# A change to a kernel

A Trainium2 kernel in raw Bass. Each change is traced through the code before it is run; then its result is given, and at the end why.

## The inputs

The reference program's inputs, by name, type and shape:

~~~text
x: float32 [6250, 256]
src: int32 [106250]
dst: int32 [106250]
L0_gnn_W_gcn: float32 [256, 64]
L0_gnn_b_gcn: float32 [64]
L0_gnn_W_out: float32 [64, 256]
L0_gnn_b_out: float32 [256]
L0_mix_w_qkv: float32 [256, 768]
L0_mix_b_qkv: float32 [768]
L0_mix_kln_g: float32 [32]
L0_mix_kln_b: float32 [32]
L0_mix_vln_g: float32 [32]
L0_mix_vln_b: float32 [32]
L0_mix_w1: float32 [256, 256]
L0_mix_b1: float32 [256]
L0_mix_w2: float32 [256, 256]
L0_mix_b2: float32 [256]
L0_ffn_Wr: float32 [256, 8]
L0_ffn_br: float32 [8]
L0_ffn_W1: float32 [8, 256, 256]
L0_ffn_b1: float32 [8, 256]
L0_ffn_g1: float32 [8, 256]
L0_ffn_be1: float32 [8, 256]
L0_ffn_m1: float32 [8, 256]
L0_ffn_v1: float32 [8, 256]
L0_ffn_W2: float32 [8, 256, 256]
L0_ffn_b2: float32 [8, 256]
L0_ffn_g2: float32 [8, 256]
L0_ffn_be2: float32 [8, 256]
L0_ffn_m2: float32 [8, 256]
L0_ffn_v2: float32 [8, 256]
L0_ffn_Wo: float32 [8, 256, 256]
L0_ffn_bo: float32 [8, 256]
L1_gnn_W: float32 [256, 256]
L1_gnn_att_src: float32 [8, 32]
L1_gnn_att_dst: float32 [8, 32]
L1_gnn_bias: float32 [256]
L1_mix_w_qkv: float32 [256, 1536]
L1_mix_w_out: float32 [512, 256]
L1_mix_b_out: float32 [256]
L1_ffn_W_gat: float32 [256, 16]
L1_ffn_att_src: float32 [4, 4]
L1_ffn_att_dst: float32 [4, 4]
L1_ffn_b_gat: float32 [16]
L1_ffn_ln_gamma: float32 [16]
L1_ffn_ln_beta: float32 [16]
L1_ffn_W1: float32 [4, 256, 512]
L1_ffn_b1: float32 [4, 512]
L1_ffn_W2: float32 [4, 512, 256]
L1_ffn_b2: float32 [4, 256]
L1_ffn_edge_index: int32 [2, 131072]
~~~

## The kernel

This version passes the check below. Parts that the changes do not touch are left out, as marked.

~~~python
from contextlib import ExitStack
import concourse.bass as bass
from concourse import mybir
F32 = mybir.dt.float32
BF16 = mybir.dt.bfloat16
I32 = mybir.dt.int32
U32 = mybir.dt.uint32
ALU = mybir.AluOpType
ACT = mybir.ActivationFunctionType
AXX = mybir.AxisListType.X
ENG = mybir.EngineType
P = 128
N = 6250
D = 256
C = D // P
W = -(-N // P)
# ... lines 17 to 21 left out
assert W % TPI == 0 and HALF <= 512
HEADS = 8
HC0 = 32
HC1 = 64
GCN = 64
GH, GC = 8, 32
GROW = GH * GC + GH
E0, E1 = 8, 4
HID1 = 512
FH, FC = 4, 4
FROW = FH * FC + FH
LN_EPS = 1e-5
BN_EPS = 1e-3
GE = 50000 * 2 + N
GB = 832
# ... lines 37 to 43 stand in the diff
GSLOTS = -(-(GB + W - 1) // TURN) * TURN
FSLOTS = -(-(FB + W - 1) // TURN) * TURN
assert GB * P >= GE
class Phase:
    def __init__(self, nc, tag):
        self.nc, self.tag, self.ctx, self.sems = nc, tag, ExitStack(), []
    def __enter__(self):
        return self
    def __exit__(self, *a):
        if self.sems:
            self.nc.clear_and_free_semaphores(self.sems)
            self.nc.all_engine_barrier()
        self.ctx.close()
    def sb(self, name, shape, dt=F32):
        return self.ctx.enter_context(self.nc.sbuf_tensor(f"{self.tag}_{name}", shape, dt))
    def ps(self, name, shape, dt=F32):
        return self.ctx.enter_context(self.nc.psum_tensor(f"{self.tag}_{name}", shape, dt))
    def sem(self, name):
        self.sems.append(self.nc.alloc_semaphore(f"{self.tag}_{name}"))
        return self.sems[-1]
class Steps:
    def __init__(self, eng, sem, start=0):
        self.eng, self.sem, self.n = eng, sem, start
    def then(self, ins):
        ins.then_inc(self.sem, 1)
        self.n += 1
        self.eng.wait_ge(self.sem, self.n)
# ... lines 71 to 74 left out
def constants(nc, R):
    with Phase(nc, "cst") as f:
        made = f.sem("made")
        row_i = f.sb("row_i", [P, P], I32)
        with nc.Block() as block:
            @block.gpsimd
            def _(g):
                st = Steps(g, made)
                st.then(g.memset(R.ident[:, :], 0.0))
                st.then(g.affine_select(out=R.ident[:, :], in_=R.ident[:, :], compare_op=ALU.not_equal, fill=1.0,
                                        base=0, pattern=[[-1, P]], channel_multiplier=1))
                st.then(g.iota(row_i[:, :], pattern=[[1, P]], base=0, channel_multiplier=0))
# ... lines 87 to 91 left out
def place_edges(nc, R, A):
    with Phase(nc, "pos") as f:
# ... lines 94 to 98 left out
        one = f.sb("one", [P, FB])
# ... lines 100 to 107 left out
        loaded, tri_made, step, counted, summed = (f.sem(n) for n in ("loaded", "tri", "step", "counted", "summed"))
        with nc.Block() as block:
# ... lines 110 to 125 left out
            def _(v):
# ... lines 127 to 131 left out
                for w in range(W + 1):
                    ins = v.tensor_scalar(junk[:, :], win[:, :], float(w), None, ALU.is_equal, ALU.add,
                                          accum_out=tot[:, w:w + 1])
                    st.then(ins)
                v.sem_inc(counted, 1)
# ... lines 137 to 147 left out
def degrees(nc, R, A):
    BAT = 16
    TURNS = GB // (2 * BAT)
    with Phase(nc, "deg") as f:
# ... lines 152 to 164 left out
        loaded, step, hot, used, zeroed, counted, summed, rooted = (
            f.sem(n) for n in ("loaded", "step", "hot", "used", "zeroed", "counted", "summed", "rooted"))
        std = f.sb("std", [P, W])
        with nc.Block() as block:
# ... lines 169 to 173 left out
            def _(v):
# ... lines 175 to 182 left out
                with v.Fori(0, TURNS) as i:
                    for g in range(2):
                        v.wait_ge(used, 2 * i)
                        col = (2 * i + g) * BAT
                        v.tensor_tensor(ohlo[:, g], R.iota[:, :].unsqueeze(1).to_broadcast([P, BAT, P]),
                                        lo[:, bass.ds(col, BAT)].unsqueeze(2).to_broadcast([P, BAT, P]),
                                        ALU.is_equal).then_inc(hot, 1)
                        v.tensor_tensor(ohhi[:, g], R.iota[:, 0:W].unsqueeze(1).to_broadcast([P, BAT, W]),
                                        hi[:, bass.ds(col, BAT)].unsqueeze(2).to_broadcast([P, BAT, W]),
                                        ALU.is_equal).then_inc(hot, 1)
# ... lines 193 to 195 left out
                v.sem_inc(counted, 1)
# ... lines 197 to 199 left out
                v.sem_inc(counted, 1)
# ... lines 201 to 207 left out
            def _(t):
                t.wait_ge(zeroed, 1)
                t.matmul(deg[:, 0:W], zero[:, :], zero[:, 0:W], start=True, stop=False, skip_group_check=True)
                with t.Fori(0, TURNS) as i:
                    for g in range(2):
                        t.wait_ge(hot, 4 * i + 2 * g + 2)
# ... lines 214 to 219 left out
def slot_tables(nc, R, tag, start, rec, nblocks, nslots, src_ix, dst_rel, wtab, wnext):
    J = -(-nslots // P)
    with Phase(nc, tag) as f:
# ... lines 223 to 237 left out
        made, step, tabbed, gathered, split, turned, put, wout, win_done = (
            f.sem(n) for n in ("made", "step", "tabbed", "gathered", "split", "turned", "put", "wout", "win_done"))
        gath = [f.sem(f"gath{j}") for j in range(J)]
        with nc.Block() as block:
            @block.gpsimd
            def _(g):
                g.iota(slot_i[:, :], pattern=[[P, J]], base=0, channel_multiplier=1).then_inc(made, 1)
                g.iota(iw[:, :], pattern=[[1, W]], base=0, channel_multiplier=0).then_inc(made, 1)
                g.wait_ge(tabbed, 1)
                for j in range(J):
                    g.indirect_dma_start(edge[:, j].rearrange("p e k -> p (e k)"), None, rec,
                                         bass.IndirectOffsetOnAxis(blk_i[:, j:j + 1], 0)).then_inc(gath[j], 16)
            @block.vector
            def _(v):
# ... lines 252 to 257 left out
                st.then(v.tensor_tensor(cmp[:, :, :], sf[:, 1:W].unsqueeze(1).to_broadcast([P, J, W - 1]),
                                        slot[:, :].unsqueeze(2).to_broadcast([P, J, W - 1]), ALU.is_le))
                st.then(v.tensor_reduce(win[:, :], cmp[:, :, :], AXX, ALU.add))
                st.then(v.tensor_tensor(blk[:, :], slot[:, :], win[:, :], ALU.subtract))
# ... lines 262 to 265 left out
                v.sem_inc(tabbed, 1)
                for j in range(J):
                    v.wait_ge(gath[j], 16)
                    v.tensor_scalar(srcf[:, j], edge[:, j, :, 0], float(N - 1), None, ALU.min).then_inc(split, 1)
                    v.tensor_scalar(dstf[:, j], edge[:, j, :, 1], off[:, j:j + 1], None,
                                    ALU.subtract).then_inc(split, 1)
                for j in range(J):
                    v.wait_ge(turned, j + 1)
                    v.tensor_copy(src_ix[:, j * P:(j + 1) * P], pt[:, 2 * (j % 2), 0:P]).then_inc(put, 1)
                    v.tensor_copy(dst_rel[:, j * P:(j + 1) * P], pt[:, 2 * (j % 2) + 1, 0:P]).then_inc(put, 1)
            @block.tensor
            def _(t):
                for j in range(J):
                    t.wait_ge(split, 2 * (j + 1))
                    if j >= 2:
                        t.wait_ge(put, 2 * (j - 1))
                    t.transpose(pt[:, 2 * (j % 2), 0:P], srcf[:, j], R.ident[:, :])
                    t.transpose(pt[:, 2 * (j % 2) + 1, 0:P], dstf[:, j], R.ident[:, :]).then_inc(turned, 1)
            @block.sync
            def _(s):
                s.wait_ge(tabbed, 1)
                with nc.allow_non_contiguous_dma(reason="one number per slot, once"):
# ... lines 288 to 294 stand in the diff
        self.R = R
        self.stats = f.sb("stats", [P, TPI, 6])
        self.mv = f.sb("mv", [P, TPI, 2])
        self.var = f.sb("var", [P, TPI])
        self.std = f.sb("std", [P, TPI])
        self.rstd = f.sb("rstd", [P, TPI])
        self.xn = f.sb("xn", [P, TPI, D])
        self.xt = f.sb("xt", [P, TPI, C, P])
        self.pt = f.ps("pt", [P, 2, 512])
        self.s_stat, self.s_mv, self.s_var, self.s_std, self.s_rstd = (
            f.sem(n) for n in ("stat", "mv", "var", "std", "rstd"))
        self.s_seen = f.sem("seen")
        self.s_xn, self.s_tp, self.s_xt, self.s_xr = (f.sem(n) for n in ("xn", "tp", "xt", "xr"))
    def vector(self, v, i):
        R = self.R
        for j in range(TPI):
            v.bn_stats(self.stats[:, j], R.X[:, bass.ds(TPI * i + j, 1), :].rearrange("p a d -> p (a d)")).then_inc(self.s_stat, 1)
        v.wait_ge(self.s_stat, TPI * i + TPI)
        v.sem_inc(self.s_seen, 1)
# ... lines 314 to 320 left out
        v.wait_ge(self.s_tp, TPI * i)
        for j in range(TPI):
            v.tensor_scalar(self.xn[:, j], R.X[:, bass.ds(TPI * i + j, 1), :].rearrange("p a d -> p (a d)"),
                            self.mv[:, j, 0:1], self.rstd[:, j:j + 1], ALU.subtract, ALU.mult).then_inc(self.s_xn, 1)
# ... lines 325 to 327 left out
    def scalar_copy(self, a, i, j):
        a.wait_ge(self.s_tp, TPI * i + j + 1)
        src = self.pt[:, j % 2, 0:C * P].rearrange("p (c t) -> p c t", c=C)
        a.activation(self.xt[:, j], src, ACT.Copy).then_inc(self.s_xt, 1)
        a.activation(self.R.XT[:, :, bass.ds((TPI * i + j) * P, P)], src, ACT.Copy).then_inc(self.s_xr, 1)
    def tensor(self, t, i, j):
        t.wait_ge(self.s_xn, TPI * i + j + 1)
        t.wait_ge(self.s_xr, TPI * i + (j - 1 if j >= 2 else 0))
        for c in range(C):
            mm = t.transpose(self.pt[:, j % 2, c * P:(c + 1) * P], self.xn[:, j, c * P:(c + 1) * P], self.R.ident[:, :])
        mm.then_inc(self.s_tp, 1)
def kv_phase(nc, R, A, L):
# ... lines 340 to 348 left out
    with Phase(nc, f"kv{L}") as f:
# ... lines 350 to 372 left out
        s_w, s_st, s_z, s_ready, s_x = (f.sem(n) for n in ("w", "st", "z", "ready", "x"))
        s_kvp, s_kc, s_sq, s_red, s_ve, s_sd, s_r2, s_rm = (
            f.sem(n) for n in ("kvp", "kc", "sq", "red", "ve", "sd", "r2", "rm"))
        s_k1, s_k2, s_k3, s_kv, s_ep, s_ec, s_tab, s_tab_d, s_out, s_acc, s_gm = (
            f.sem(n) for n in ("k1", "k2", "k3", "kv", "ep", "ec", "tab", "tabd", "out", "acc", "gm"))
        s_xa = f.sem("xa")
        s_kdone = s_k3 if first else s_k1
        loads = 6 if first else 4
        with nc.Block() as block:
            @block.sync
            def _(s):
                s.dma_start(wkv[:, :, :], rows(wkv_d)).then_inc(s_w, 16)
                s.dma_start(wext[:, :, 0:ext_d.shape[1]], rows(ext_d)).then_inc(s_w, 16)
                if first:
# ... lines 387 to 390 left out
                    s.wait_ge(s_z, 2)
# ... lines 392 to 412 left out
            def _(v):
                st = Steps(v, s_st)
                v.memset(zero[:, :], 0.0).then_inc(s_z, 1)
                if first:
                    v.memset(R.X[:, W - 1, :], 0.0).then_inc(s_z, 1)
# ... lines 418 to 443 left out
                v.sem_inc(s_ready, 1)
                with v.Fori(0, ITER) as i:
# ... lines 446 to 485 left out
                    else:
                        v.tensor_copy(tabt[:, :, :], ext[:, :, 0:TAB]).then_inc(s_tab, 1)
                        v.tensor_copy(R.adst[:, bass.ds(TPI * i, TPI), :], ext[:, :, TAB:EXT]).then_inc(s_tab_d, 1)
# ... lines 489 to 492 left out
                v.wait_ge(s_acc, 1)
                v.tensor_copy(R.kvsum[:, 0:PAIRS * P], pacc[:, 0:PAIRS * P])
            def evac(a, i, j):
                a.wait_ge(s_ep, TPI * i + j + 1)
                a.activation(ext[:, j], pext[:, 0:EXT], ACT.Copy).then_inc(s_ec, 1)
# ... lines 498 to 518 left out
            def _(t):
                t.wait_ge(s_z, 1)
# ... lines 521 to 550 left out
                t.sem_inc(s_acc, 1)
# ... lines 552 to 559 left out
def fold0(nc, R, A):
    with Phase(nc, "fold0") as f:
# ... lines 562 to 572 left out
        loaded, made, step, masked, mixed, copied, folded = (
            f.sem(n) for n in ("loaded", "made", "step", "masked", "mixed", "copied", "folded"))
        with nc.Block() as block:
# ... lines 576 to 585 left out
            def _(v):
# ... lines 587 to 597 left out
                v.sem_inc(copied, 1)
# ... lines 599 to 603 left out
            def _(t):
# ... lines 605 to 611 left out
                t.wait_ge(copied, 1)
# ... lines 613 to 621 left out
def fold1(nc, R, A):
    K = HEADS * HC1 // P
    with Phase(nc, "fold1") as f:
# ... lines 625 to 627 left out
        wout = f.sb("wout", [P, K, D])
# ... lines 629 to 631 left out
        loaded, made, masked, mixed, copied, folded, red = (
            f.sem(n) for n in ("loaded", "made", "masked", "mixed", "copied", "folded", "red"))
        with nc.Block() as block:
            @block.sync
            def _(s):
                s.dma_start(wqt[:, :, :], rows(A.m1_wqt)).then_inc(loaded, 16)
                s.dma_start(wout[:, :, :], rows(A.m1_wout)).then_inc(loaded, 16)
            @block.gpsimd
            def _(g):
                block_mask(g, Steps(g, made), diag, HC1)
                g.partition_all_reduce(R.gmaxa[:, :], R.gmax[:, :], P, bass.bass_isa.ReduceOp.max).then_inc(red, 1)
            @block.vector
            def _(v):
# ... lines 645 to 649 left out
                v.tensor_copy(m1[:, :, :], pm[:, :, 0:D]).then_inc(copied, 1)
# ... lines 651 to 653 left out
            def _(t):
# ... lines 655 to 659 left out
                t.wait_ge(copied, 1)
# ... lines 661 to 667 left out
def mixer0(nc, R, A):
    with Phase(nc, "mix0") as f:
# ... lines 670 to 673 left out
        po = f.ps("po", [P, 2, 512])
        s_w, s_h, s_g, s_o, s_a, s_free = (f.sem(n) for n in ("w", "h", "g", "o", "a", "free"))
        with nc.Block() as block:
# ... lines 677 to 681 left out
            def _(t):
                t.wait_ge(s_w, 32)
                with t.Fori(0, ITER) as i:
                    t.wait_ge(s_g, 4 * i)
                    for fb in range(C):
                        for h in range(2):
                            for c in range(C):
                                mm = t.matmul(ph[:, 2 * fb + h, 0:HALF], R.weff[:, c, fb * P:(fb + 1) * P],
                                              R.XT[:, c, bass.ds(i * TOK + h * HALF, HALF)], start=(c == 0),
# ... lines 691 to 693 left out
                    for j in range(TPI):
                        t.wait_ge(s_a, TPI * i + (j - 1 if j >= 2 else 0))
                        t.matmul(po[:, j % 2, 0:D], R.ones[0:1, :], b2[0:1, :], start=True, stop=False)
                        for c in range(C):
                            mm = t.matmul(po[:, j % 2, 0:D], hid[:, c, j * P:(j + 1) * P], w2[:, c, :], start=False,
# ... lines 699 to 707 left out
                            a.activation(hid[:, fb, h * HALF:(h + 1) * HALF], ph[:, 2 * fb + h, 0:HALF], ACT.Gelu,
                                         bias=R.beff[:, fb:fb + 1]).then_inc(s_g, 1)
            @block.vector
            def _(v):
                with v.Fori(0, ITER) as i:
                    for j in range(TPI):
                        v.wait_ge(s_o, TPI * i + j + 1)
                        xj = xtile(R, TPI * i + j)
                        v.tensor_tensor(xj, xj, po[:, j % 2, 0:D], ALU.add).then_inc(s_a, 1)
def edges(nc, R, tag, table, nslots, src_ix, dst_rel, wtab, wnext, acc, heads=0, width=0, adst=None, gmax=None):
    F = acc.shape[2]
    FEAT = heads * width
    ROW = table.shape[1]
    Q = nslots // TURN
# ... lines 722 to 732 stand in the diff
            z = f.sb("z", [P, GROUP, heads])
            lz = f.sb("lz", [P, GROUP, heads])
# ... lines 735 to 851 stand in the diff
                        if heads:
                            t.wait_ge(s_msg, q + 1)
# ... lines 854 to 870 stand in the diff
        z = f.sb("z", [P, W, heads])
        zm = f.sb("zm", [P, W, heads])
        s_in, s_st, s_go, s_ex = (f.sem(n) for n in ("in", "st", "go", "ex"))
        with nc.Block() as block:
            @block.sync
            def _(s):
                s.dma_start(acc[:, :, :], table.rearrange("(t p) d -> p t d", p=P)).then_inc(s_in, 16)
            @block.vector
            def _(v):
                st = Steps(v, s_st)
                st.then(v.tensor_tensor(zm[:, :, :], adst[:, :, :], gmax[:, :].unsqueeze(1).to_broadcast([P, W, heads]),
                                        ALU.add))
                st.then(v.scalar_tensor_tensor(zm[:, :, :], zm[:, :, :], 0.2, zm[:, :, :], ALU.mult, ALU.max))
                v.wait_ge(s_in, 16)
                st.then(v.tensor_tensor(z[:, :, :], acc[:, :, FEAT:FEAT + heads], adst[:, :, :], ALU.add))
                st.then(v.scalar_tensor_tensor(z[:, :, :], z[:, :, :], 0.2, z[:, :, :], ALU.mult, ALU.max))
                st.then(v.tensor_tensor(z[:, :, :], z[:, :, :], zm[:, :, :], ALU.subtract))
                v.sem_inc(s_go, 1)
                v.wait_ge(s_ex, 1)
                a4 = acc[:, :, 0:FEAT].rearrange("p t (h c) -> p t h c", h=heads)
                v.tensor_tensor(a4, a4, acc[:, :, FEAT:FEAT + heads].unsqueeze(3).to_broadcast([P, W, heads, width]),
                                ALU.mult)
            @block.scalar
            def _(a):
                a.wait_ge(s_go, 1)
                a.activation(acc[:, :, FEAT:FEAT + heads], z[:, :, :], ACT.Exp).then_inc(s_ex, 1)
# ... lines 897 to 901 left out
def gcn_finish(nc, R, A):
    with Phase(nc, "gcnf") as f:
        wout = f.sb("wout", [GCN + 1, D])
# ... lines 905 to 908 left out
        pt = f.ps("pt", [P, 2, 512])
        po = f.ps("po", [P, 2, 512])
        s_w, s_st, s_sq, s_rt, s_ready, s_h, s_t, s_c, s_o, s_a, s_m = (
            f.sem(n) for n in ("w", "st", "sq", "rt", "ready", "h", "t", "c", "o", "a", "m"))
        with nc.Block() as block:
            @block.sync
            def _(s):
                s.dma_start(wout[0:GCN, :], A.gcn_wout).then_inc(s_w, 16)
                s.dma_start(wout[GCN:GCN + 1, :], A.gcn_bout).then_inc(s_w, 16)
                s.dma_start(bg[:, :], spread(A.gcn_b)).then_inc(s_w, 16)
            @block.vector
            def _(v):
                st = Steps(v, s_st)
                st.then(v.tensor_scalar(nd[:, :], R.gcn[:, :, GCN], 1.0, None, ALU.max))
                v.sem_inc(s_sq, 1)
# ... lines 924 to 930 left out
                with v.Fori(0, ITER) as i:
# ... lines 932 to 934 left out
                    for j in range(TPI):
                        v.wait_ge(s_o, TPI * i + j + 1)
                        xj = xtile(R, TPI * i + j)
                        v.tensor_tensor(xj, xj, po[:, j % 2, 0:D], ALU.add).then_inc(s_a, 1)
            @block.scalar
            def _(a):
                a.wait_ge(s_sq, 1)
                a.activation(nd[:, :], nd[:, :], ACT.Sqrt).then_inc(s_rt, 1)
                with a.Fori(0, ITER) as i:
                    a.wait_ge(s_o, TPI * i)
                    for j in range(TPI):
                        a.wait_ge(s_t, TPI * i + j + 1)
                        a.activation(ht[:, j], pt[0:GCN + 1, j % 2, 0:P], ACT.Copy).then_inc(s_c, 1)
            @block.tensor
            def _(t):
                t.wait_ge(s_w, 48)
                t.wait_ge(s_m, 1)
                with t.Fori(0, ITER) as i:
                    t.wait_ge(s_h, i + 1)
                    for j in range(TPI):
                        t.wait_ge(s_c, TPI * i + (j - 1 if j >= 2 else 0))
                        t.transpose(pt[0:GCN + 1, j % 2, 0:P], h[:, j], R.ident[:, :]).then_inc(s_t, 1)
                        t.wait_ge(s_c, TPI * i + j + 1)
                        t.wait_ge(s_a, TPI * i + (j - 1 if j >= 2 else 0))
                        t.matmul(po[:, j % 2, 0:D], ht[:, j], wout[:, :], start=True, stop=True).then_inc(s_o, 1)
def gates0(nc, R, A):
    with Phase(nc, "gate0") as f:
# ... lines 962 to 970 left out
        po = f.ps("po", [P, 2, 512])
        s_w, s_l, s_m, s_e, s_gt, s_gc, s_o, s_a, s_xr, s_c = (
            f.sem(n) for n in ("w", "l", "m", "e", "gt", "gc", "o", "a", "xr2", "c"))
        s_g = [f.sem(f"g{k}") for k in range(5)]
        with nc.Block() as block:
# ... lines 976 to 981 left out
            def _(v):
                v.wait_ge(s_w, 48)
                with v.Fori(0, ITER) as i:
                    nm.vector(v, i)
                    v.wait_ge(s_l, TPI * i + TPI)
                    v.tensor_tensor(lg[:, :, :], pl[:, 0:TPI * E0].rearrange("p (t e) -> p t e", e=E0),
                                    br[:, :].unsqueeze(1).to_broadcast([P, TPI, E0]), ALU.add).then_inc(s_g[0], 1)
# ... lines 989 to 991 left out
                    v.tensor_tensor(lg[:, :, :], lg[:, :, :], mx[:, :].unsqueeze(2).to_broadcast([P, TPI, E0]),
                                    ALU.subtract).then_inc(s_m, 1)
# ... lines 994 to 998 left out
                    v.tensor_tensor(R.gate[:, bass.ds(TPI * i, TPI), 0:E0], lg[:, :, :],
                                    mx[:, :].unsqueeze(2).to_broadcast([P, TPI, E0]), ALU.mult).then_inc(s_c, 1)
                    v.tensor_tensor(lg[:, :, :], lg[:, :, :], mx[:, :].unsqueeze(2).to_broadcast([P, TPI, E0]),
                                    ALU.mult).then_inc(s_g[4], 1)
                    for j in range(TPI):
                        v.wait_ge(s_o, TPI * i + j + 1)
                        xj = xtile(R, TPI * i + j)
                        v.tensor_tensor(xj, xj, po[:, j % 2, 0:D], ALU.add).then_inc(s_a, 1)
            @block.scalar
            def _(a):
                with a.Fori(0, ITER) as i:
# ... lines 1010 to 1014 left out
                    a.activation(lg[:, :, :], lg[:, :, :], ACT.Exp).then_inc(s_e, 1)
                    for j in range(TPI):
                        a.wait_ge(s_gt, TPI * i + j + 1)
                        a.activation(gt[:, j], pg[0:E0, (j % 4) * P:(j % 4 + 1) * P], ACT.Copy).then_inc(s_gc, 1)
            @block.tensor
            def _(t):
                t.wait_ge(s_w, 48)
                with t.Fori(0, ITER) as i:
# ... lines 1023 to 1033 left out
                    for j in range(TPI):
                        t.wait_ge(s_gc, TPI * i + (j - 3 if j >= 4 else 0))
                        t.transpose(pg[0:E0, (j % 4) * P:(j % 4 + 1) * P], lg[:, j], R.ident[:, :]).then_inc(s_gt, 1)
                        t.wait_ge(s_gc, TPI * i + j + 1)
                        t.wait_ge(s_a, TPI * i + (j - 1 if j >= 2 else 0))
                        t.matmul(po[:, j % 2, 0:D], gt[:, j], bo[:, :], start=True, stop=True).then_inc(s_o, 1)
def experts0(nc, R, A):
    with Phase(nc, "exp0") as f:
# ... lines 1042 to 1050 left out
        po = f.ps("po", [P, 4, 512])
        s_w, s_b, s_st, s_v, s_rt, s_ready, s_h, s_g, s_o, s_a, s_l2 = (
            f.sem(n) for n in ("w", "b", "st", "v", "rt", "ready", "h", "g", "o", "a", "l2"))
        ix = f.sb("ix", [P, 2, GROUP8], U32)
        rec = f.sb("rec", [P, 2, GROUP8, 2], I32)
        s_seen = f.sem("seen")
        s_ix, s_sc = f.sem("ix"), [f.sem(f"sc{k}") for k in range(2)]
        with nc.Block() as block:
            @block.gpsimd
            def _(g):
                with g.Fori(0, FB // (2 * GROUP8)) as i:
                    for b in range(2):
                        g.wait_ge(s_sc[b], 16 * GROUP8 * i)
                        q = 2 * i + b
                        g.tensor_copy(ix[:, b], R.fpos[:, bass.ds(GROUP8 * q, GROUP8)]).then_inc(s_ix, 1)
                        g.tensor_copy(rec[:, b].rearrange("p t k -> p (t k)"),
                                      R.frec[:, bass.ds(GROUP8 * q, GROUP8), :].rearrange("p t k -> p (t k)"))\
                            .then_inc(s_ix, 1)
                        g.wait_ge(s_ix, 4 * i + 2 * b + 2)
                        g.sem_inc(s_seen, 1)
# ... lines 1071 to 1076 left out
            def _(s):
                s.dma_start(bn[:, :, :, :], A.f0_bn).then_inc(s_b, 16)
                for wt, wd in ((w1, A.f0_w1), (w2, A.f0_w2), (wo, A.f0_wo)):
                    for e in range(E0):
                        s.dma_start(wt[:, e], rows(wd[e])).then_inc(s_w, 16)
# ... lines 1082 to 1113 left out
            def _(v):
# ... lines 1115 to 1117 left out
                v.sem_inc(s_v, 1)
# ... lines 1119 to 1152 left out
def finish1(nc, R, A):
    with Phase(nc, "fin1") as f:
# ... lines 1155 to 1157 left out
        po = f.ps("po", [P, 2, 512])
        s_w, s_st, s_x, s_o, s_m, s_b, s_a = (f.sem(n) for n in ("w", "st", "x", "o", "m", "b", "a"))
        with nc.Block() as block:
# ... lines 1161 to 1184 left out
            def _(v):
# ... lines 1186 to 1188 left out
                with v.Fori(0, ITER) as i:
                    for j in range(TPI):
# ... lines 1191 to 1197 left out
                        v.tensor_tensor(xj, xj, po[:, j % 2, 0:D], ALU.add).then_inc(s_b, 1)
# ... lines 1199 to 1201 left out
def router_table(nc, R, A):
    FX = FH * FC
    EXT = FX + 2 * FH
    with Phase(nc, "rtab") as f:
# ... lines 1206 to 1212 left out
        s_w, s_st, s_l, s_e, s_t, s_ready, s_o, s_red = (
            f.sem(n) for n in ("w_", "st", "l", "e", "t", "ready", "o", "red"))
        with nc.Block() as block:
# ... lines 1216 to 1224 left out
            def _(v):
# ... lines 1226 to 1233 left out
                v.sem_inc(s_ready, 1)
# ... lines 1235 to 1241 left out
                v.sem_inc(s_t, 1)
                st.then(v.tensor_copy(R.rdst[:, :, :], R.rext[:, :, FROW:EXT]))
                st.then(v.tensor_reduce(gm[:, :], R.rext[:, :, FX:FROW].rearrange("p t h -> p h t"), AXX, ALU.max))
                v.sem_inc(s_red, 1)
# ... lines 1246 to 1270 left out
def router_gates(nc, R, A):
    FX = FH * FC
    K = E1
    with Phase(nc, "rgate") as f:
# ... lines 1275 to 1287 left out
        po = f.ps("po", [P, 2, 512])
        s_w, s_st, s_go, s_back, s_gs, s_gt, s_gc, s_o, s_a = (
            f.sem(n) for n in ("w", "st", "go", "back", "gs", "gt", "gc", "o", "a"))
        with nc.Block() as block:
# ... lines 1292 to 1297 left out
            def _(s):
# ... lines 1299 to 1301 left out
                s.activation(sc[:, :, :], sc[:, :, :], ACT.Exp).then_inc(s_back, 1)
                with s.Fori(0, ITER) as i:
                    for j in range(TPI):
                        s.wait_ge(s_gt, TPI * i + j + 1)
                        s.activation(gT[:, j], pg[0:K, j % 4, 0:P], ACT.Copy).then_inc(s_gc, 1)
            @block.vector
            def _(v):
# ... lines 1309 to 1326 left out
                v.sem_inc(s_go, 1)
# ... lines 1328 to 1344 left out
                v.sem_inc(s_go, 1)
# ... lines 1346 to 1350 left out
                with v.Fori(0, ITER) as i:
                    v.wait_ge(s_gt, TPI * i)
                    v.tensor_copy(gs[:, :, :], R.gate[:, bass.ds(TPI * i, TPI), 0:K]).then_inc(s_gs, 1)
                    for j in range(TPI):
                        v.wait_ge(s_o, TPI * i + j + 1)
                        xj = xtile(R, TPI * i + j)
                        v.tensor_tensor(xj, xj, po[:, j % 2, 0:D], ALU.add).then_inc(s_a, 1)
            @block.tensor
            def _(t):
                t.wait_ge(s_w, 64)
                with t.Fori(0, ITER) as i:
                    t.wait_ge(s_gs, i + 1)
                    for j in range(TPI):
                        t.wait_ge(s_gc, TPI * i + (j - 3 if j >= 4 else 0))
                        t.transpose(pg[0:K, j % 4, 0:P], gs[:, j], R.ident[:, :]).then_inc(s_gt, 1)
                        t.wait_ge(s_gc, TPI * i + j + 1)
                        t.wait_ge(s_a, TPI * i + (j - 1 if j >= 2 else 0))
                        t.matmul(po[:, j % 2, 0:D], gT[:, j], b2[:, :], start=True, stop=True).then_inc(s_o, 1)
def experts1(nc, R, A, out):
    HB = HID1 // P
    STEPS = 2 * HB
    with Phase(nc, "exp1") as f:
# ... lines 1373 to 1377 left out
        po = f.ps("po", [P, 4, 512])
        s_w, s_h, s_g, s_o, s_a, s_out = (f.sem(n) for n in ("w", "h", "g", "o", "a", "out"))
        with nc.Block() as block:
            @block.sync
            def _(s):
# ... lines 1383 to 1386 left out
                with s.Fori(0, ITER - 1) as i:
                    s.wait_ge(s_a, TPI * E1 * i + TPI * E1)
                    s.dma_start(out[bass.ds(i * TOK, TOK), :].rearrange("(t p) d -> p t d", p=P),
                                R.X[:, bass.ds(TPI * i, TPI), :]).then_inc(s_out, 16)
# ... lines 1391 to 1396 left out
            def _(t):
                t.wait_ge(s_w, 16 * (1 + 2 * E1))
                with t.Fori(0, ITER) as i:
# ... lines 1400 to 1410 left out
                    for e in range(E1):
# ... lines 1412 to 1414 left out
                        for j in range(TPI):
                            n = TPI * e + j
                            t.wait_ge(s_a, TPI * E1 * i + max(n - 3, 0))
                            for c in range(HB):
                                mm = t.matmul(po[:, n % 4, 0:D], hid[:, e % 2, c, j * P:(j + 1) * P], w2[:, e, c, :],
# ... lines 1420 to 1433 left out
            def _(v):
                with v.Fori(0, ITER) as i:
                    for e in range(E1):
                        for j in range(TPI):
                            n = TPI * e + j
                            v.wait_ge(s_o, TPI * E1 * i + n + 1)
                            v.wait_ge(s_a, TPI * E1 * i + max(n - 6, 0))
                            xj = xtile(R, TPI * i + j)
                            g = R.gate[:, bass.ds(TPI * i + j, 1), e:e + 1].rearrange("p a b -> p (a b)")
                            v.scalar_tensor_tensor(xj, po[:, n % 4, 0:D], g, xj, ALU.mult, ALU.add).then_inc(s_a, 1)
class Shared:
    pass
def build(nc, A, out):
    R = Shared()
    R.tab0 = nc.dram_tensor("tab0", [NP, GCN], F32).ap()
    R.tab1 = nc.dram_tensor("tab1", [NP, GROW], F32).ap()
# ... lines 1450 to 1456 stand in the diff
        R.ones = f.sb("ones", [P, P])
        R.mask = f.sb("mask", [P, W])
        R.X = f.sb("X", [P, W, D])
        R.XT = f.sb("XT", [P, C, NP])
        R.weff = f.sb("weff", [P, C, D])
        R.beff = f.sb("beff", [P, C])
        R.kvsum = f.sb("kvsum", [P, 512])
        R.fstart = f.sb("fstart", [P, W])
        R.gmax = f.sb("gmax", [P, GH])
        R.gmaxa = f.sb("gmaxa", [P, GH])
        R.gate = f.sb("gate", [P, W, E0])
        constants(nc, R)
        with Phase(nc, "graph") as g:
            R.gstart = g.sb("gstart", [P, W])
            R.nsrc = g.sb("nsrc", [P, W])
            R.adst = g.sb("adst", [P, W, GH])
            R.gsrc = g.sb("gsrc", [P, GT])
            R.gdst = g.sb("gdst", [P, GT])
            R.gwin = g.sb("gwin", [1, GT], I32)
            R.gwinn = g.sb("gwinn", [1, GT], I32)
            with Phase(nc, "fedge") as fe:
# ... lines 1478 to 1481 left out
                slot_tables(nc, R, "gslot", R.gstart, A.grec, GB, GT, R.gsrc, R.gdst, R.gwin, R.gwinn)
# ... lines 1483 to 1485 left out
                with Phase(nc, "gcn") as h:
                    R.gcn = h.sb("sum", [P, W, GCN + 1])
                    clear(nc, R.gcn[:, :, :])
                    edges(nc, R, "gcne", R.tab0, GSLOTS, R.gsrc, R.gdst, R.gwin, R.gwinn, R.gcn)
# ... lines 1490 to 1494 left out
            with Phase(nc, "gat") as h:
                R.gat = h.sb("sum", [P, W, GROW])
                loops(nc, R, "gloop", R.tab1, R.gat, GH, GC, R.adst, R.gmaxa)
                edges(nc, R, "gate", R.tab1, GSLOTS, R.gsrc, R.gdst, R.gwin, R.gwinn, R.gat, GH, GC, R.adst, R.gmaxa)
# ... lines 1499 to 1515 left out
def kernel(**inputs):
# ... lines 1517 to 1520 left out
    pad = np.full(GB * P - GE, PAD_NODE, np.int32)
# ... lines 1522 to 1561 left out
~~~

## The check

Each version is built for the chip and then run in the instruction-level simulator with its race detector on. The run must end, and the outputs must be finite and agree with the reference within bounds. A version can fail by a data race, a semaphore race, a deadlock, NaN or inf, wrong values, a read of memory that it has not written, or a refusal by the build. The simulator fills memory that was never written with NaN and refuses most reads of bytes that still belong to an earlier tile.

## Change 1, to the kernel above

~~~diff
--- before.py
+++ after.py
@@ -37,7 +37,7 @@
 FE = 131072
 FB = FE // P
 PAD_NODE = 8192
-GROUP = 5
+GROUP = 4
 NBUF = 4
 TURN = NBUF * GROUP
 GROUP8 = 8
@@ -288,7 +288,7 @@
                     s.dma_start(R.wdram[0:J * P].rearrange("(j p) -> p j", p=P), win_i[:, :]).then_inc(wout, 16)
                 s.wait_ge(wout, 16)
                 s.dma_start(wtab[0:1, :], R.wdram[0:J * P].unsqueeze(0)).then_inc(wout, 16)
-                s.dma_start(wnext[0:1, 0:J * P - GROUP], R.wdram[GROUP:J * P].unsqueeze(0)).then_inc(wout, 16)
+                s.dma_start(wnext[0:1, 0:J * P - 2 * GROUP], R.wdram[2 * GROUP:J * P].unsqueeze(0)).then_inc(wout, 16)
                 s.wait_ge(wout, 48)
 class Norm:
     def __init__(self, f, R):
@@ -722,11 +722,10 @@
     with Phase(nc, tag) as f:
         rowsb = f.sb("rows", [P, NBUF, GROUP, F])
         ix = f.sb("ix", [P, NBUF, GROUP], U32)
-        hot = f.sb("hot", [P, 2, GROUP, P])
-        po = f.ps("po", [P, 4, 512])
+        hot = f.sb("hot", [P, NBUF, GROUP, P])
+        po = f.ps("po", [P, GROUP, 512])
         s_rows = [f.sem(f"rows{b}") for b in range(NBUF)]
-        s_ix, s_free, s_hot, s_hfree, s_sum, s_acc, s_one, s_seen = (
-            f.sem(n) for n in ("ix", "free", "hot", "hfree", "sum", "acc", "one", "seen"))
+        s_ix, s_hot, s_sum, s_acc, s_one, s_seen = (f.sem(n) for n in ("ix", "hot", "sum", "acc", "one", "seen"))
         if heads:
             hott = f.sb("hott", [P, 2, GROUP, P])
             adw = f.sb("adw", [P, 2, GROUP, heads])
@@ -735,117 +734,130 @@
             zm = f.sb("zm", [P, GROUP, heads])
             lm = f.sb("lm", [P, GROUP, heads])
             ptt = f.ps("ptt", [P, GROUP * P])
-            pad = f.ps("pad", [P, 512])
+            pad = f.ps("pad", [P, 2, 512])
             s_tp, s_tt, s_adw, s_ad, s_z, s_zm, s_lz, s_lm, s_d, s_ex, s_msg = (
                 f.sem(n) for n in ("tp", "tt", "adw", "ad", "z", "zm", "lz", "lm", "d", "ex", "msg"))
+        def windows(engine, at, n):
+            _, ws = nc.values_load_multi_w_load_instructions(
+                at, engines=(engine,), min_val=0, max_val=W - 1,
+                skip_runtime_bounds_check_because="a count of at most W - 1 windows")
+            assert len(ws) == n
+            return ws
         with nc.Block() as block:
             @block.gpsimd
             def _(g):
+                def gather(b, copied):
+                    g.wait_ge(s_ix, copied)
+                    g.sem_inc(s_seen, 1)
+                    for u in range(GROUP):
+                        g.indirect_dma_start(rowsb[:, b, u, 0:ROW], None, table,
+                                             bass.IndirectOffsetOnAxis(ix[:, b, u:u + 1], 0)).then_inc(s_rows[b], 16)
                 with g.Fori(0, Q) as i:
                     for b in range(NBUF):
-                        g.wait_ge(s_ix, NBUF * i + b + 1)
-                        g.sem_inc(s_seen, 1)
-                        for u in range(GROUP):
-                            g.indirect_dma_start(rowsb[:, b, u, 0:ROW], None, table,
-                                                 bass.IndirectOffsetOnAxis(ix[:, b, u:u + 1], 0))\
-                                .then_inc(s_rows[b], 16)
-            def turned(a, q, par):
-                a.wait_ge(s_tp, q + 1)
-                a.activation(hott[:, par], ptt[:, :].rearrange("p (u e) -> p u e", u=GROUP), ACT.Copy)\
-                    .then_inc(s_tt, 1)
-            def windows(engine, at, n):
-                _, ws = nc.values_load_multi_w_load_instructions(
-                    at, engines=(engine,), min_val=0, max_val=W - 1,
-                    skip_runtime_bounds_check_because="a count of at most W - 1 windows")
-                assert len(ws) == n
-                return ws
-            def window_scores(a, par, ws):
-                for u in range(GROUP):
-                    ins = a.activation(adw[:, par, u], adst[:, bass.ds(ws[u], 1), :].rearrange("p a h -> p (a h)"),
-                                       ACT.Copy)
-                ins.then_inc(s_adw, 1)
+                        gather(b, NBUF * i + b + 1)
+                if heads:
+                    gather(0, NBUF * Q + 1)
             @block.scalar
             def _(a):
+                def indices(q, b):
+                    a.activation(ix[:, b], src_ix[:, bass.ds(GROUP * q, GROUP)], ACT.Copy).then_inc(s_ix, 1)
+                def window_scores(par, ws):
+                    for u in range(GROUP):
+                        ins = a.activation(adw[:, par, u], adst[:, bass.ds(ws[u], 1), :].rearrange("p a h -> p (a h)"),
+                                           ACT.Copy)
+                    ins.then_inc(s_adw, 1)
+                def turned(q, par):
+                    a.wait_ge(s_tp, q + 1)
+                    a.activation(hott[:, par], ptt[:, :].rearrange("p (u e) -> p u e", u=GROUP), ACT.Copy)\
+                        .then_inc(s_tt, 1)
+                def weight(q, b):
+                    a.wait_ge(s_d, q + 1)
+                    a.activation(rowsb[:, b, :, FEAT:FEAT + heads], z[:, :, :], ACT.Exp).then_inc(s_ex, 1)
+                for b in range(NBUF):
+                    indices(b, b)
                 if heads:
-                    window_scores(a, 0, windows(ENG.Activation, wtab[0:1, 0:GROUP], GROUP))
-                    turned(a, 0, 0)
+                    ws = windows(ENG.Activation, wtab[0:1, 0:2 * GROUP], 2 * GROUP)
+                    for q in range(2):
+                        window_scores(q, ws[q * GROUP:(q + 1) * GROUP])
+                        turned(q, q)
+                    weight(0, 0)
                 with a.Fori(0, Q) as i:
                     if heads:
                         ws = windows(ENG.Activation, wnext[0:1, bass.ds(TURN * i, TURN)], TURN)
                     for b in range(NBUF):
                         q = NBUF * i + b
-                        a.wait_ge(s_free, q + 1)
-                        a.activation(ix[:, b], src_ix[:, bass.ds(GROUP * q, GROUP)], ACT.Copy).then_inc(s_ix, 1)
                         if heads:
-                            a.wait_ge(s_d, q + 1)
-                            a.activation(rowsb[:, b, :, FEAT:FEAT + heads], z[:, :, :], ACT.Exp).then_inc(s_ex, 1)
+                            weight(q + 1, (b + 1) % NBUF)
                             a.wait_ge(s_ad, q + 1)
-                            window_scores(a, (b + 1) % 2, ws[b * GROUP:(b + 1) * GROUP])
-                            turned(a, q + 1, (b + 1) % 2)
+                            window_scores(b % 2, ws[b * GROUP:(b + 1) * GROUP])
+                        a.wait_ge(s_sum, GROUP * q + GROUP)
+                        indices(q + NBUF, b)
+                        if heads:
+                            turned(q + 2, b % 2)
             @block.vector
             def _(v):
+                def one_hot(q, b):
+                    v.tensor_tensor(hot[:, b], R.iota[:, :].unsqueeze(1).to_broadcast([P, GROUP, P]),
+                                    dst_rel[:, bass.ds(GROUP * q, GROUP)].unsqueeze(2).to_broadcast([P, GROUP, P]),
+                                    ALU.is_equal).then_inc(s_hot, 1)
+                def exponents(q, b, gathered):
+                    v.wait_ge(s_ad, q + 1)
+                    ad = pad[:, b % 2, 0:GROUP * heads].rearrange("p (u h) -> p u h", h=heads)
+                    v.tensor_tensor(zm[:, :, :], ad, gmax[:, :].unsqueeze(1).to_broadcast([P, GROUP, heads]),
+                                    ALU.add).then_inc(s_zm, 1)
+                    v.wait_ge(s_rows[b], gathered)
+                    v.tensor_tensor(z[:, :, :], ad, rowsb[:, b, :, FEAT:FEAT + heads], ALU.add).then_inc(s_z, 1)
+                    v.wait_ge(s_zm, q + 1)
+                    v.scalar_tensor_tensor(lm[:, :, :], zm[:, :, :], 0.2, zm[:, :, :], ALU.mult, ALU.max)\
+                        .then_inc(s_lm, 1)
+                    v.wait_ge(s_z, q + 1)
+                    v.scalar_tensor_tensor(lz[:, :, :], z[:, :, :], 0.2, z[:, :, :], ALU.mult, ALU.max)\
+                        .then_inc(s_lz, 1)
+                    v.wait_ge(s_lm, q + 1)
+                    v.wait_ge(s_lz, q + 1)
+                    v.tensor_tensor(z[:, :, :], lz[:, :, :], lm[:, :, :], ALU.subtract).then_inc(s_d, 1)
                 if F > ROW:
                     v.memset(rowsb[:, :, :, ROW:F], 1.0).then_inc(s_one, 1)
-                def one_hot(q, par):
-                    v.wait_ge(s_hfree, q + 1)
-                    v.tensor_tensor(hot[:, par], R.iota[:, :].unsqueeze(1).to_broadcast([P, GROUP, P]),
-                                    dst_rel[:, bass.ds(GROUP * q, GROUP)].unsqueeze(2).to_broadcast([P, GROUP, P]),
-                                    ALU.is_equal).then_inc(s_hot, 1)
                 one_hot(0, 0)
+                one_hot(1, 1)
+                if heads:
+                    exponents(0, 0, 16 * GROUP)
                 with v.Fori(0, Q) as i:
                     wt = windows(ENG.DVE, wtab[0:1, bass.ds(TURN * i, TURN)], TURN)
                     for b in range(NBUF):
                         q = NBUF * i + b
-                        ws = wt[b * GROUP:(b + 1) * GROUP]
                         if heads:
-                            v.wait_ge(s_ad, q + 1)
-                            ad = pad[:, (b % 2) * 64:(b % 2) * 64 + GROUP * heads].rearrange("p (u h) -> p u h", h=heads)
-                            v.tensor_tensor(zm[:, :, :], ad, gmax[:, :].unsqueeze(1).to_broadcast([P, GROUP, heads]),
-                                            ALU.add).then_inc(s_zm, 1)
-                            v.wait_ge(s_ex, q)
-                            v.wait_ge(s_rows[b], 16 * GROUP * i + 16 * GROUP)
-                            v.tensor_tensor(z[:, :, :], ad, rowsb[:, b, :, FEAT:FEAT + heads], ALU.add)\
-                                .then_inc(s_z, 1)
-                            v.wait_ge(s_zm, q + 1)
-                            v.scalar_tensor_tensor(lm[:, :, :], zm[:, :, :], 0.2, zm[:, :, :], ALU.mult, ALU.max)\
-                                .then_inc(s_lm, 1)
-                            v.wait_ge(s_z, q + 1)
-                            v.scalar_tensor_tensor(lz[:, :, :], z[:, :, :], 0.2, z[:, :, :], ALU.mult, ALU.max)\
-                                .then_inc(s_lz, 1)
-                            v.wait_ge(s_lm, q + 1)
-                            v.wait_ge(s_lz, q + 1)
-                            v.tensor_tensor(z[:, :, :], lz[:, :, :], lm[:, :, :], ALU.subtract).then_inc(s_d, 1)
-                            one_hot(q + 1, (b + 1) % 2)
                             v.wait_ge(s_ex, q + 1)
                             m = rowsb[:, b, :, 0:FEAT].rearrange("p u (h c) -> p u h c", h=heads)
                             v.tensor_tensor(m, m, rowsb[:, b, :, FEAT:FEAT + heads].unsqueeze(3)
                                             .to_broadcast([P, GROUP, heads, width]), ALU.mult).then_inc(s_msg, 1)
-                        else:
-                            one_hot(q + 1, (b + 1) % 2)
+                            nb = (b + 1) % NBUF
+                            exponents(q + 1, nb, 16 * GROUP * (i + 1 + (b + 1) // NBUF))
+                        one_hot(q + 2, (b + 2) % NBUF)
                         for u in range(GROUP):
                             v.wait_ge(s_sum, GROUP * q + u + 1)
-                            if True:
-                                v.wait_ge(s_acc, GROUP * q + u + 4)
-                            aw = acc[:, bass.ds(ws[u], 1), :].rearrange("p a d -> p (a d)")
-                            v.tensor_tensor(aw, aw, po[:, (GROUP * b + u) % 4, 0:F], ALU.add).then_inc(s_acc, 1)
+                            v.wait_ge(s_acc, GROUP * q + u + GROUP)
+                            aw = acc[:, bass.ds(wt[b * GROUP + u], 1), :].rearrange("p a d -> p (a d)")
+                            v.tensor_tensor(aw, aw, po[:, u, 0:F], ALU.add).then_inc(s_acc, 1)
             @block.tensor
             def _(t):
-                t.sem_inc(s_free, NBUF)
-                t.sem_inc(s_hfree, 2)
-                t.sem_inc(s_acc, 4)
-                def scores(q, par):
+                def scores(q, b):
                     t.wait_ge(s_hot, q + 1)
                     for u in range(GROUP):
-                        mm = t.transpose(ptt[:, u * P:(u + 1) * P], hot[:, par, u], R.ident[:, :])
+                        mm = t.transpose(ptt[:, u * P:(u + 1) * P], hot[:, b, u], R.ident[:, :])
                     mm.then_inc(s_tp, 1)
                     t.wait_ge(s_tt, q + 1)
                     t.wait_ge(s_adw, q + 1)
                     for u in range(GROUP):
-                        o = par * 64 + u * heads
-                        mm = t.matmul(pad[:, o:o + heads], hott[:, par, u], adw[:, par, u], start=True, stop=True)
+                        o = u * heads
+                        mm = t.matmul(pad[:, b % 2, o:o + heads], hott[:, b % 2, u], adw[:, b % 2, u], start=True, stop=True)
                     mm.then_inc(s_ad, 1)
+                t.sem_inc(s_acc, GROUP)
+                if F > ROW:
+                    t.wait_ge(s_one, 1)
                 if heads:
                     scores(0, 0)
+                    scores(1, 1)
                 with t.Fori(0, Q) as i:
                     for b in range(NBUF):
                         q = NBUF * i + b
@@ -854,17 +866,12 @@
                         else:
                             t.wait_ge(s_hot, q + 1)
                             t.wait_ge(s_rows[b], 16 * GROUP * i + 16 * GROUP)
-                            if F > ROW:
-                                t.wait_ge(s_one, 1)
                         for u in range(GROUP):
                             t.wait_ge(s_acc, GROUP * q + u + 1)
-                            mm = t.matmul(po[:, (GROUP * b + u) % 4, 0:F], hot[:, b % 2, u], rowsb[:, b, u, :],
-                                          start=True, stop=True).then_inc(s_sum, 1)
-                        t.wait_ge(s_sum, GROUP * q + GROUP)
-                        t.sem_inc(s_free, 1)
-                        t.sem_inc(s_hfree, 1)
+                            t.matmul(po[:, u, 0:F], hot[:, b, u], rowsb[:, b, u, :], start=True, stop=True)\
+                                .then_inc(s_sum, 1)
                         if heads:
-                            scores(q + 1, (b + 1) % 2)
+                            scores(q + 2, (b + 2) % NBUF)
 def loops(nc, R, tag, table, acc, heads, width, adst, gmax):
     FEAT = heads * width
     with Phase(nc, tag) as f:
@@ -1450,7 +1457,7 @@
     R.tabr = nc.dram_tensor("tabr", [NP, FROW], F32).ap()
     R.fsorted = nc.dram_tensor("fsorted", [FE, 2], I32).ap()
     R.wdram = nc.dram_tensor("wdram", [16 * P], I32).ap()
-    GT, FT = -(-(GSLOTS + GROUP) // P) * P, -(-(FSLOTS + GROUP) // P) * P
+    GT, FT = -(-(GSLOTS + TURN) // P) * P, -(-(FSLOTS + TURN) // P) * P
     with Phase(nc, "all") as f:
         R.ident = f.sb("ident", [P, P])
         R.iota = f.sb("iota", [P, P])
~~~

### Trace

**1. Hunks, in order.**
- Constants: `GROUP` 5→4, so `TURN` 20→16.
- `slot_tables`: `wnext` is shifted by `2 * GROUP` = 8.
- `edges` buffers: `hot` goes to NBUF copies, `po` to `[P, GROUP, 512]`, `pad` to two banks, `ptt` shrinks to 512 columns. `s_free` and `s_hfree` go.
- Pool queue: `gather` helper, plus one extra gather when `heads`.
- Scalar: indices run 4 groups ahead, window scores and turned copies 2 ahead, exp 1 ahead.
- Vector: `exponents` 1 ahead, `one_hot` 2 ahead.
- Tensor: `scores` 2 ahead; the self wait on `s_sum` goes and the `s_one` wait moves up.
- `build`: `GT`, `FT` padded by `TURN`.

**2. Sizes.** W = 49. GSLOTS = ceil(880/16)*16 = 880, Q = 55. GT = ceil(896/128)*128 = 896. FB = 1024, FSLOTS = 1072, Q = 67, FT = ceil(1088/128)*128 = 1152. Both slot counts still cover blocks + 48.

**3. Do the lookaheads leave the tables?** Last q for the G lists is 219.
- `indices(223)` reads columns 892..895, inside 896.
- `one_hot(221)` reads 884..887.
- `wtab` and `wnext` are read up to 16*54+15 = 879, and `wnext` is written for 0..887.

For the F lists last q is 267. `indices(271)` reads up to 1087, inside FT; `wnext` is read to 1071 and written to 1143. `wdram` holds 2048. The allocations of the F lists are left out; the slot table is sized by `nslots`. GT and FT were also 896 and 1152 before, so the same records are gathered. The clamp of `blk_i` (lines 262-265) is left out and unchanged.

**4. Is the shift right?** At q, `window_scores(b % 2, ws[b*GROUP:...])` uses `wnext[4q..4q+3]` = `wdram[4q+8..]`, the windows of group q+2. The prologue takes `wtab[0:8]` for groups 0 and 1. Correct, and the registers on Activation are 8+16 against 5+20 before.

**5. Space.** With heads, PSUM is 4 (`po`) + 1 (`ptt`, 2048 bytes) + 2 (`pad`) = 7 banks, as before (4+2+1). In the large `gate` phase SBUF changes: rows 21120→16896, `hot` 5120→8192, `hott` 5120→4096, a net decrease. In `gcne` the net growth is about 2 KiB, but its accumulator is 12740 bytes against 51744 for `gat`. No overflow indicated.

**6. Prologue with heads.**
- Scalar issues four `indices` (`s_ix`=4), fills `adw[0]` (`s_adw`=1) and waits `s_tp`≥1.
- Vector builds hot 0 and 1 (`s_hot`=2) with no waits on fresh buffers.
- Tensor: `scores(0)` gives `s_tp`=1, scalar copies (`s_tt`=1), matmul gives `s_ad`=1. `scores(1)` rewrites `ptt` only after `s_tt`≥1, then `s_ad`=2.
- Vector: `exponents(0)` waits `s_ad`≥1 and `s_rows[0]`≥64, gives `s_d`=1. Scalar `weight(0)` gives `s_ex`=1.

No cycle here.

**7. Trip q=0.** Vector passes `s_ex`≥1, multiplies (`s_msg`=1), runs `exponents(1)` on `s_ad`≥2 and `s_rows[1]`≥64 (`s_d`=2), builds hot 2 (`s_hot`=3). Tensor passes `s_msg`≥1 and `s_acc`≥1..4 from the initial 4, giving `s_sum`=4. Scalar does `weight(1)`, fills `adw[0]` (`s_adw`=3), passes `s_sum`≥4, issues `indices(4)` (`s_ix`=5), and `turned(2)` waits `s_tp`≥3, met by `scores(2)` which needs only `s_hot`≥3. That copy releases the tensor queue. No circular wait.

**8. Trip q=3, the wrap.** `exponents(4, 0, 64*(i+1+1))` waits `s_rows[0]`≥128. That gather waits `s_ix`≥5, met at q=0. A middle trip, q=102 (i=25, b=2): buffer 3, wait 64*26, the 26th filling of buffer 3. Counts fit.

**9. Last trip, q=219.** `exponents(220)` waits `s_rows[0]`≥64*56. Buffer 0 gets 55 groups in the loop and one from `gather(0, NBUF * Q + 1)`, which needs `s_ix`≥221; the total is 224. `s_ad`≥221 came at q=218. `scores(221)` needs `s_hot`, `s_tt`, `s_adw` at 222; each totals 2+220. The extra rows have clamped sources and windows at most 48. No drain starves.

**10. Gather reuse without `s_free`: are `rowsb[b]` and `ix[b]` safe?** `a.wait_ge(s_sum, GROUP * q + GROUP)` precedes `indices(q + NBUF, b)`. All four matmuls of q are complete; tensor had waited `s_msg`≥q+1, vector had waited the full `s_rows` count and `s_ex`. So the gather that read `ix[b]`, the exp write, the multiply and the matmul reads all precede the new gather. Four DMAs share a semaphore, but only the full 64 is awaited, and the next four cannot start earlier. Closed.

**11. `hot` without `s_hfree`.** `one_hot(q + 2)` overwrites the buffer of q-2. Vector awaited `s_sum`≥4(q-2)+4 in trip q-2, and the transposes of `scores(q-2)` preceded through `s_ad`. Safe in both modes.

**12. `z`, `lz`, `lm`, `zm`.** `exponents(q+1)` follows `v.wait_ge(s_ex, q + 1)`; scalar awaited `s_d`≥q+1 first, so the subtract and the exp of q have finished with `z`, `lz`, `lm`. `zm` was last read by `lm`, awaited through `s_lm`. Closed by the `s_ex` wait.

**13. `adw`, `hott`, `pad`, `ptt`.** Scalar rewrites `adw[q%2]` and `hott[q%2]` after `s_ad`≥q+1. `pad[q%2]` is rewritten by `scores(q+2)` after `s_msg`≥q+1, which follows vector's reads in `exponents(q)`. `pad[(q+1)%2]` is another bank. The Trainium skill's PSUM page makes two engines on one bank and quadrant a collision; the former two halves of one bank are now separate banks. `ptt` is rewritten after `s_tt`.

**14. `po` and `acc`.** Matmul (q,u) waits `s_acc`≥4q+u+1: for q=1,u=0 that is 5, the first add finished, so bank 0 is free. Vector's wait at 4q+u+4 means every earlier add is complete. The first vector increment follows `s_sum`≥1, itself after `t.sem_inc(s_acc, GROUP)`, so the mixed increments are ordered.

**15. Without heads.** F=65, ROW=64: the ones column is memset, and `t.wait_ge(s_one, 1)` stands before all matmuls; gathers write only `0:ROW`. Tensor waits `s_hot`≥q+1 and `s_rows[b]`≥64i+64; scalar waits `s_sum`. No extra gather, and the surplus indices are harmless. Operands stay legal: matmuls read SBUF, write PSUM, and each add has one PSUM input.

**16. Weighing.** No fault follows from the printed lines. The riskiest new access is the gather into `rowsb[b]` with `s_free` gone; scalar's `s_sum` wait before `indices(q + NBUF, b)` closes it. Remaining doubt lies in left-out allocations and builder limits. The forecast is a pass.

Verdict before the run: it passes the check (chance of passing: 87 in 100).

### Result

The version passed the check.

## Why change 1 passed

A near version failed with a data race:

~~~text
PsumBankConflict: PSUM bank conflict (core 0): PE WRITE(gate_pad) and the earlier DVE READ(gate_pad) both use PSUM bank 5, partitions 0-31, and nothing orders them: the earlier instruction is DVE instruction #3173 and engine PE is only synchronized with DVE instructions through #3171.
Prior Instruction I-6045 : DVE TensorTensor wait:S[gate_rows0]>=64 out=[dt.float32@gate_z_set:[[32, 128], [1, 32]]] in=[dt.float32@gate_pad_set:[[512, 128], [1, 32]], dt.float32@gate_rows_set+256:[[4224, 128], [264, 4], [1, 8]]] op=AluOpType.add  update:S[gate_z]++1
[cut]
~~~

From that version to this one:

~~~diff
--- before.py
+++ after.py
@@ -735,5 +735,5 @@
             lm = f.sb("lm", [P, GROUP, heads])
             ptt = f.ps("ptt", [P, GROUP * P])
-            pad = f.ps("pad", [P, 512])
+            pad = f.ps("pad", [P, 2, 512])
             s_tp, s_tt, s_adw, s_ad, s_z, s_zm, s_lz, s_lm, s_d, s_ex, s_msg = (
                 f.sem(n) for n in ("tp", "tt", "adw", "ad", "z", "zm", "lz", "lm", "d", "ex", "msg"))
@@ -803,5 +803,5 @@
                 def exponents(q, b, gathered):
                     v.wait_ge(s_ad, q + 1)
-                    ad = pad[:, (b % 2) * 64:(b % 2) * 64 + GROUP * heads].rearrange("p (u h) -> p u h", h=heads)
+                    ad = pad[:, b % 2, 0:GROUP * heads].rearrange("p (u h) -> p u h", h=heads)
                     v.tensor_tensor(zm[:, :, :], ad, gmax[:, :].unsqueeze(1).to_broadcast([P, GROUP, heads]),
                                     ALU.add).then_inc(s_zm, 1)
@@ -850,6 +850,6 @@
                     t.wait_ge(s_adw, q + 1)
                     for u in range(GROUP):
-                        o = (b % 2) * 64 + u * heads
-                        mm = t.matmul(pad[:, o:o + heads], hott[:, b % 2, u], adw[:, b % 2, u], start=True, stop=True)
+                        o = u * heads
+                        mm = t.matmul(pad[:, b % 2, o:o + heads], hott[:, b % 2, u], adw[:, b % 2, u], start=True, stop=True)
                     mm.then_inc(s_ad, 1)
                 t.sem_inc(s_acc, GROUP)
~~~

The easiest place to break is `pad`. In the prologue, running scores two groups ahead lets TensorE write group 1's scores while VectorE still reads group 0's. In the prologue, `scores(1, 1)` waits on `s_hot`, `s_tt` and `s_adw`, none of which follows the `pad` reads of `exponents(0, 0, 16 * GROUP)`. The near version kept both parities in one `pad` bank, 64 columns apart. Its message names the `z` add, waiting for `gate_rows0` at 64, as the unordered DVE read in bank 5. The PE instruction is not named; it is likely a matmul of `scores(1, 1)`.

The deciding rule is in the message and in the Trainium skill's PSUM page: two engines in one bank and quadrant collide even on disjoint columns. Here `pad = f.ps("pad", [P, 2, 512])`, with `pad[:, b % 2, ...]` in both reader and writer, gives each parity its own bank.

Reuse of one parity is ordered by code: `scores(q + 2, ...)` follows `t.wait_ge(s_msg, q + 1)`. That increment comes after `exponents(q)` through `s_d` and `s_ex`. In the kernel before the change one bank sufficed, because `scores(q + 1, ...)` stood behind the same `s_msg` wait and only `scores(0, 0)` ran ahead. On a chip this is not run.

The trace in hindsight. The forecast was right. Step 13 came nearest: it named the two banks and ordered same-parity reuse by `s_msg`. It argued the loop case; step 6 walked the prologue, where the near version's reported DVE read lies, without naming the overlap there. The recount agrees: 4 + 1 + 2 PSUM banks with `pad` starting at bank 5, as the message says; `s_rows[0]` ends at 64*56 = 3584; `s_hot`, `s_tt` and `s_adw` end at 222. The result settles, for this build and simulator, step 16's doubts about left-out allocations and builder limits, including the left-out lines of steps 3 and 5.

To carry over. When a TensorE producer is moved further ahead of a VectorE reader, check the prologue as well as the loop for writes that nothing orders after the reads, and compare them by PSUM bank and quadrant, not by columns.
